# A change to a kernel

A Trainium2 kernel in raw Bass. Each change is traced through the code before it is run; then its result is given, and at the end why.

## The inputs

From the reference program:

~~~python
kernel_name = 'mk_xattn_seq_d4_seqx_r8_eb9bf3'
~~~

The reference program's inputs, by name, type and shape:

~~~text
x: float32 [8, 100, 256]
ctx_1024: float32 [8, 1444, 128]
pos_1xS: int32 [1, 100]
mask_BxS2_bk0: bool [8, 1444]
mask_BxS_ik0: int32 [8, 100]
L0_xattn_ln_q_g: float32 [256]
L0_xattn_ln_q_b: float32 [256]
L0_xattn_Wq: float32 [256, 1024]
L0_xattn_Wkv: float32 [128, 2048]
L0_xattn_Wo: float32 [1024, 256]
L0_xattn_attn_gate: float32 [1]
L0_xattn_ln_ff_g: float32 [256]
L0_xattn_ln_ff_b: float32 [256]
L0_xattn_W1: float32 [256, 1024]
L0_xattn_W2: float32 [1024, 256]
L0_xattn_ff_gate: float32 [1]
L1_xattn_ln_in_w: float32 [256]
L1_xattn_ln_post_attn_w: float32 [256]
L1_xattn_ln_post_cross_w: float32 [256]
L1_xattn_v_qkv: float32 [256, 768]
L1_xattn_l_qkv: float32 [256, 768]
L1_xattn_v_dense: float32 [256, 256]
L1_xattn_l_dense: float32 [256, 256]
L1_xattn_cq_w: float32 [256, 128]
L1_xattn_ckv_w: float32 [128, 256]
L1_xattn_cdense_w: float32 [128, 256]
L1_xattn_v_gate: float32 [256, 688]
L1_xattn_v_up: float32 [256, 688]
L1_xattn_v_down: float32 [688, 256]
L1_xattn_l_gate: float32 [256, 688]
L1_xattn_l_up: float32 [256, 688]
L1_xattn_l_down: float32 [688, 256]
L2_xattn_W_mem: float32 [256, 128]
L2_xattn_W_gate: float32 [256, 512]
L2_xattn_b_gate: float32 [256]
L2_xattn_norm_w: float32 [256]
L3_xattn_W_mem: float32 [256, 128]
L3_xattn_W_gate: float32 [256, 512]
L3_xattn_b_gate: float32 [256]
L3_xattn_norm_w: float32 [256]
~~~

## The kernel

This version passes the check below. Parts that the changes do not touch are left out, as marked.

~~~python
import numpy as np
import concourse.bass as bass
from concourse import mybir
from contextlib import ExitStack
FP32 = mybir.dt.float32
FP32R = mybir.dt.float32r
U8 = mybir.dt.uint8
I32 = mybir.dt.int32
ALU = mybir.AluOpType
ACT = mybir.ActivationFunctionType
AX = mybir.AxisListType
P = 128
B, S, D = 8, 100, 256
T = B * S
HALF = T // 2
C = D // P
SK, DM = 1444, 128
HEADS = 16
DH0 = 64
F0 = 1024
HD1, CHD1 = 16, 8
FF1 = 688
FC1 = -(-FF1 // P)
BIG = 3.0e38
FMAX = 3.4e38
CHUNKS = 12
FULL = 10
TAIL = (SK - FULL * P) // 2
assert FULL * P + 2 * TAIL == SK
def chunk_rows(c):
    return P if c < FULL else TAIL
def chunk_start(c):
    return c * P if c < FULL else FULL * P + (c - FULL) * TAIL
PIECES = [(0, 512), (512, 1024), (1024, SK)]
WIDE = dict(groups=[[128] * 4, [128] * 3, [128] * 3, [128, 128, 64]],
            q_pieces=[(0, 3), (3, 6), (6, 8), (8, 11), (11, 14), (14, 16)],
            tiles=[[c] for c in range(CHUNKS)], ring=3, item_slots=10, rb_slot=8)
NARROW = dict(groups=[[S]], q_pieces=[(0, 1)],
              tiles=[[0, 1, 2, 3], [4, 5, 6, 7], [8, 9], [10, 11]], ring=2, item_slots=3, rb_slot=3)
ATTS = [dict(WIDE, kind=0, c_pieces=2), dict(WIDE, kind=1, c_pieces=1),
        dict(NARROW, kind=2, c_pieces=1), dict(NARROW, kind=3, c_pieces=1)]
def head_at(n):
    return 2 * n if n < HEADS // 2 else 2 * n - HEADS + 1
LEAD = 1024
def batch_counts(a):
    nu = sum(len(g) for g in a["groups"])
    ng, nt, nq = len(a["groups"]), len(a["tiles"]), len(a["q_pieces"])
    return dict(raw_t=16, raw_n=32, raw_m=16 if a["kind"] == 0 else 0, q_in=16,
                t_hi=1, n_hi=1, t_lo=1, n_lo=1, bias=1 if a["kind"] == 0 else 0,
                qbd=1 if a["kind"] == 1 else 0, q_mm=nq, q_hi=nq, q_lo=nq,
                s_mm=3 * nu, s_neg=3 * nu, nmax=nu, p_exp=nu, rden=nu, diag=nu,
                t_mm=ng * nt, pt_hi=ng * nt, pt_lo=ng * nt, pv_mm=ng * nt,
                rb_mm=ng, rb_sb=ng, o_ev=ng, c_mm=a["c_pieces"], c_ev=a["c_pieces"])
COUNTS = [batch_counts(a) for a in ATTS]
STARTED_BY = dict(sync=["raw_t", "raw_n", "raw_m", "q_in"],
# ... lines 56 to 59 left out
def build_layers(nc, ins, out):
    ctx = ExitStack()
    with ctx:
        def sb(name, shape, dt=FP32):
            return ctx.enter_context(nc.sbuf_tensor(name, shape, dt))
        def sem(name):
            return ctx.enter_context(nc.semaphore(name))
# ... lines 67 to 95 left out
        ps = ctx.enter_context(nc.psum_tensor("ps", [P, 8, 512], FP32))
# ... lines 97 to 100 left out
        outT = work[:, 1536:3136]
# ... lines 102 to 126 left out
        wv0 = watt[:, 1024:2048]
        wck = watt[:, 2048:2176]
        wcv = watt[:, 2176:2304]
        wcvh = watt[:, 0:2048].rearrange("p (h n) -> p h n", h=HEADS)
        wmem = watt[:, 0:256].rearrange("p (c n) -> p c n", c=C)
        wmemT = watt[:, 256:512]
        wgate = watt[:, 512:1536].rearrange("p (c n) -> p c n", c=4)
        big8 = big[:, :].rearrange("p (c t) -> p c t", c=8)
# ... lines 135 to 140 left out
        cT = big[:, T:2 * T]
        qbd1 = big[:, 4 * T:6 * T]
        hexp = big[:, 0:12 * HALF].rearrange("p (e c t) -> p e c t", e=2, c=FC1)
        mc = big[:, 0:2 * T].rearrange("p (c t) -> p c t", c=C)
# ... lines 145 to 154 left out
        VEC = {n: k for k, n in enumerate(
            ["ln_q_g", "ln_q_b", "ln_ff_g", "ln_ff_b", "ln_in", "ln_cross", "ln_post", "n2", "n3", "b2", "b3"])}
        def vcol(name, c):
            return vec[:, 2 * VEC[name] + c:2 * VEC[name] + c + 1]
        A = {n: sem(n) for names in STARTED_BY.values() for n in names}
# ... lines 160 to 182 left out
        DENSE = ["q0", "o0", "f1", "f2", "qk", "rt", "vt", "d1", "cq", "cd", "gu", "dn", "g2", "g3"]
# ... lines 184 to 216 left out
        def at(l, name, i, j, k=0):
            n = COUNTS[l][name]
            return i * (2 * n) + (base[l][name] + j * n + k)
        def done(l, name):
            return base[l + 1][name]
        def wait(eng, l, name, i, j, k=0):
            eng.wait_ge(A[name], at(l, name, i, j, k))
        def carry_wait(eng, name):
            eng.sem_inc(passed[name], 1)
        def next_batch(i, j):
            return i, j + 1
        def plan(a, k, nxt):
            groups = a["groups"]
            last = k == len(groups) - 1
            if last and not nxt:
                return []
            ng = 0 if last else k + 1
            items = [("q", x) for x in range(len(a["q_pieces"]))] if last else []
            items += [("s", ng, u, j) for u in range(len(groups[ng])) for j in range(3)]
            n = len(items)
            return [(m * a["item_slots"] // n, it) for m, it in enumerate(items)]
        def unit_index(a, g, u):
            return sum(len(x) for x in a["groups"][:g]) + u
        def unit_col(a, g, u):
            return sum(sum(x) for x in a["groups"][:g]) + sum(a["groups"][g][:u])
        def slot_of(a, g, u, j):
            odd = (g if len(a["groups"]) > 1 else j) % 2
            return 4 * odd + u
        def q_cols(a, x):
            h0, h1 = a["q_pieces"][x]
            return h0 * S, h1 * S
        def q_need(a, col):
            return next(x + 1 for x in range(len(a["q_pieces"])) if q_cols(a, x)[1] >= min(col, q_cols(a, len(a["q_pieces"]) - 1)[1]))
        def s_cols(a):
            return P if a["kind"] < 2 else S
        block = ctx.enter_context(nc.Block())
        @block.sync
        def _(sp):
# ... lines 255 to 257 left out
            for dst, src in [(vec[:, :], ins["vec"]), (ident[:, :], ins["ident"]),
# ... lines 259 to 261 left out
                             (tt_i, ins["tt"].partition_broadcast(P))]:
                sp.dma_start(dst, src).then_inc(load_consts, 16)
            sp.dma_start(wq, ins["wq"]).then_inc(load_w0, 16)
            sp.dma_start(wk0, ins["wk0"]).then_inc(load_w0, 16)
            sp.dma_start(wv0, ins["wv0"]).then_inc(load_w0, 16)
            def attention_loads(l):
                a = ATTS[l]
                with sp.Fori(0, B // 2) as i:
                    for j in range(2):
# ... lines 271 to 280 left out
                        if l == 0:
                            sp.dma_start(qb[:, j, :].rearrange("p (c t) -> p c t", c=8),
                                         big8[:, :, bass.ds(b * S, S)]).then_inc(A["q_in"], 16)
                        elif l == 1:
                            sp.dma_start(qb[:, j, 0:S], cq[:, bass.ds(b * S, S)]).then_inc(A["q_in"], 16)
                        else:
                            sp.dma_start(qb[:, j, 0:2 * S].rearrange("p (c t) -> p c t", c=C),
                                         x[:, :, bass.ds(b * S, S)]).then_inc(A["q_in"], 16)
                        if l == 0:
                            wait(sp, l, "bias", i, j - 1, 1)
# ... lines 291 to 312 left out
            sp.dma_start(causal, ins["causal"]).then_inc(load_rot, 16)
            sp.wait_ge(A["c_mm"], done(0, "c_mm"))
            sp.dma_start(wck, ins["wck"]).then_inc(load_w1att, 16)
            sp.dma_start(wcv, ins["wcv"]).then_inc(load_w1att, 16)
# ... lines 317 to 321 left out
            with sp.Fori(0, B // 2) as i:
                for j in range(2):
                    b = sp.snap(i * 2 + j)
                    sp.wait_ge(sa_ctt, i * 2 + (LEAD + j - 1))
                    carry_wait(sp, "loads")
                    sp.dma_start(qkb[:, j, :, :], qk[:, :, bass.ds(b * S, S)]).then_inc(sa_in[j], 16)
                    sp.dma_start(vb[:, j, :], vtok[:, bass.ds(b, 1), :].rearrange("p o d -> p (o d)"))\
                      .then_inc(sa_in[j], 16)
# ... lines 330 to 358 left out
        def _(pe):
# ... lines 360 to 362 left out
            def bank(t, m):
                return ps[:, 4 * t + m % 4, 0:HALF]
            def half(ap, t):
                return ap[:, t * HALF:(t + 1) * HALF]
# ... lines 367 to 382 left out
            def dense(name, tiles, operands, ready):
                for t in range(2):
                    ready(t)
                    for m in range(tiles):
                        if m >= 4:
                            pe.wait_ge(ev[name], t * tiles + m - 3)
                        ops = operands(t, m)
                        rows = ops[0][0].shape[1]
                        for n, (w, v) in enumerate(ops):
                            last = pe.matmul(bank(t, m)[0:rows, :], w, v, start=n == 0, stop=n == len(ops) - 1)
                        last.then_inc(mm[name], 1)
            def attention(l):
                a = ATTS[l]
                groups, tiles, ring = a["groups"], a["tiles"], a["ring"]
                nu = sum(len(g) for g in groups)
                nq, nt, ngr = len(a["q_pieces"]), len(tiles), len(groups)
                def q_piece(i, j, xq):
                    p = j % 2
                    c0, c1 = q_cols(a, xq)
                    if xq < 3:
                        wait(pe, l, "s_neg", i, j - 1, 3 * nu - 3 + xq + 1)
                    else:
                        wait(pe, l, "q_lo", i, j, xq - 2)
                    if l == 1:
                        wait(pe, l, "qbd", i, j, 1)
                    elif xq == 0:
                        wait(pe, l, "q_in", i, j, 16)
                    dst = ps[:, xq % 3, :]
                    if l == 0:
                        h0, h1 = a["q_pieces"][xq]
                        for n in range(h0, h1):
                            h = head_at(n)
                            r = DH0 * (h % 2)
                            last = pe.matmul(dst[:, (n - h0) * S:(n - h0 + 1) * S], wk0[r:r + DH0, h // 2, :],
                                             qb[r:r + DH0, p, (h // 2) * S:(h // 2 + 1) * S], start=True, stop=True)
                    elif l == 1:
                        last = pe.matmul(dst[:, 0:c1 - c0], wck, qbd1[:, c0:c1], start=True, stop=True)
                    else:
                        for c in range(C):
                            last = pe.matmul(dst[:, 0:S], wmem[:, c, :], qb[:, p, c * S:(c + 1) * S],
                                             start=c == 0, stop=c == C - 1)
                    last.then_inc(A["q_mm"], 1)
                def s_piece(i, j, g, u, jj):
                    p = j % 2
                    n = 3 * unit_index(a, g, u) + jj
                    col = unit_col(a, g, u)
                    m = s_cols(a)
                    if jj == 0:
                        wait(pe, l, "q_lo", i, j, q_need(a, col + m))
                    if n == 0:
                        wait(pe, l, "t_lo", i, j, 1)
                    if n < 3:
                        if nq == 1 and n > 0:
                            wait(pe, l, "s_neg", i, j - 1, 3 * nu - 3 + n + 1)
                        else:
                            wait(pe, l, "q_lo", i, j, nq if nq == 1 else nq - 3 + n + 1)
                    else:
                        wait(pe, l, "s_neg", i, j, n - 2)
                    k0, k1 = PIECES[jj]
                    dst = ps[0:m, jj, 0:k1 - k0]
                    for r, (w, v) in enumerate([(qhi, thi), (qhi, tlo), (qlo, thi)]):
                        last = pe.matmul(dst, w[:, p, col:col + m], v[:, p, k0:k1], start=r == 0, stop=r == 2)
                    last.then_inc(A["s_mm"], 1)
                def t_tile(i, j, k, c):
                    tt = k * nt + c
                    if c == 0:
                        wait(pe, l, "p_exp", i, j, unit_index(a, k, len(groups[k]) - 1) + 1)
                    wait(pe, l, "pt_lo", i, j, tt - ring + 1)
                    dst = ps[:, 3 + tt % ring, :]
                    off = 0
                    for ch in tiles[c]:
                        kr, ks = chunk_rows(ch), chunk_start(ch)
                        for u, rows in enumerate(groups[k]):
                            src = wide[0:rows, slot_of(a, k, u, j), ks:ks + kr]
                            last = pe.transpose(dst[0:kr, off:off + rows], src, ident[0:rows, 0:rows])
                            off += rows
                    last.then_inc(A["t_mm"], 1)
                def pv_tile(i, j, k, c):
                    p = j % 2
                    tt = k * nt + c
                    if c == 0:
                        wait(pe, l, "n_lo", i, j, 1)
                        wait(pe, l, "o_ev", i, j, k)
                    wait(pe, l, "pt_lo", i, j, tt + 1)
                    w = sum(groups[k])
                    for n, ch in enumerate(tiles[c]):
                        kr = chunk_rows(ch)
                        for r, (lh, rh) in enumerate([(nhi, pthi), (nhi, ptlo), (nlo, pthi)]):
                            last = pe.matmul(ps[:, 6, 0:w], lh[0:kr, p, ch, :],
                                             rh[0:kr, tt % ring, n * w:(n + 1) * w],
                                             start=ch == 0 and r == 0, stop=ch == CHUNKS - 1 and r == 2)
                    last.then_inc(A["pv_mm"], 1)
                def rb(i, j, k):
                    wait(pe, l, "diag", i, j, unit_index(a, k, len(groups[k]) - 1) + 1)
                    if k == 0:
                        wait(pe, l, "c_ev", i, j, 0)
                    else:
                        wait(pe, l, "rb_sb", i, j, k)
                    off = 0
                    for u, rows in enumerate(groups[k]):
                        last = pe.matmul(ps[:, 7, off:off + rows], ones[0:rows, :], diag[0:rows, u, 0:rows],
                                         start=True, stop=True)
                        off += rows
                    last.then_inc(A["rb_mm"], 1)
                def c_stage(i, j):
                    wait(pe, l, "o_ev", i, j, ngr)
                    for xc_ in range(a["c_pieces"]):
                        if xc_ == 0:
                            wait(pe, l, "rb_sb", i, j, ngr)
                        else:
                            wait(pe, l, "c_ev", i, j, xc_)
                        if l == 0:
                            for h in range(8 * xc_, 8 * xc_ + 8):
                                r, c = DH0 * (h % 2), (h // 2 - 4 * xc_) * S
                                n = next(n for n in range(HEADS) if head_at(n) == h)
                                last = pe.matmul(ps[r:r + DH0, 7, c:c + S], wv0[:, h * DH0:(h + 1) * DH0],
                                                 outT[:, n * S:(n + 1) * S], start=True, stop=True)
                        elif l == 1:
                            for h in range(HEADS):
                                last = pe.matmul(ps[:, 7, 0:S], wcvh[:, h, :], outT[:, h * S:(h + 1) * S],
                                                 start=h == 0, stop=h == HEADS - 1)
                        else:
                            for c in range(C):
                                last = pe.matmul(ps[:, 7, c * S:(c + 1) * S], wmemT[:, c * P:(c + 1) * P],
                                                 outT[:, 0:S], start=True, stop=True)
                        last.then_inc(A["c_mm"], 1)
                def item(i, j, it):
                    if it[0] == "q":
                        q_piece(i, j, it[1])
                    else:
                        s_piece(i, j, *it[1:])
                def step(i, j, k, nxt):
                    last = k == ngr - 1
                    items = plan(a, k, nxt)
                    for s in range(nt + 2):
                        if s < nt:
                            t_tile(i, j, k, s)
                        for at_slot, it in items:
                            if at_slot == s:
                                item(*(next_batch(i, j) if last else (i, j)), it)
                        if s >= 2:
                            pv_tile(i, j, k, s - 2)
                        if s == a["rb_slot"]:
                            rb(i, j, k)
                    if last:
                        c_stage(i, j)
                for xq in range(nq):
                    q_piece(0, 0, xq)
                for u in range(len(groups[0])):
                    for jj in range(3):
                        s_piece(0, 0, 0, u, jj)
                with pe.Fori(0, B // 2 - 1) as i:
                    for j in range(2):
                        for k in range(ngr):
                            step(i, j, k, True)
                for j in range(2):
                    for k in range(ngr):
                        step(B // 2 - 1, j, k, j == 0)
            pe.wait_ge(pos_ok, 5)
            for n in range(2):
                last = pe.matmul(ps[:, 7, n * S:(n + 1) * S], postab[:, n * P:(n + 1) * P], onehot, start=True, stop=True)
            last.then_inc(cossin_mm, 1)
            norm(0, True)
            def ready(t):
                pe.wait_ge(norm_ok, 2 * t + 2)
                if t == 0:
                    pe.wait_ge(load_w0, 48)
                    pe.wait_ge(cossin_ok, 1)
# ... lines 551 to 553 left out
            def ready(t):
                pe.wait_ge(A["c_ev"], done(0, "c_ev"))
                pe.wait_ge(load_wo, 16)
            dense("o0", 2, lambda t, m: [(wo[:, c, m * P:(m + 1) * P], half(big8[:, c, :], t)) for c in range(8)], ready)
            norm(1, True)
            def ready(t):
                pe.wait_ge(norm_ok, 4 + 2 * t + 2)
                pe.wait_ge(load_w12, 32)
            dense("f1", 8, lambda t, m: [(w1[:, c, m * P:(m + 1) * P], half(xn[:, c, :], t)) for c in range(C)], ready)
            def ready(t):
                pe.wait_ge(ev["f1"], 8 * t + 8)
            dense("f2", 2, lambda t, m: [(w2[:, c, m * P:(m + 1) * P], half(big8[:, c, :], t)) for c in range(8)], ready)
            norm(2, False)
            def experts(w, t, m, n=P):
                return [(w[:, e, c, m * P:m * P + n], half(xe[:, e, c, :], t)) for e in range(2) for c in range(C)]
            def ready(t):
                pe.wait_ge(xe_l, t + 1)
                pe.wait_ge(load_qkv, 48)
# ... lines 572 to 580 left out
            def ready(t):
                pe.wait_ge(ev["vt"], 4 * t + 4)
                pe.wait_ge(load_rot, 32)
            dense("rt", 4, lambda t, m: [(rot, half(qk[:, m, :], t))], ready)
            def sa_scores(i, j):
                p = j % 2
                pe.wait_ge(sa_kbd, i * 2 + (LEAD + j + 1))
                for n in range(4):
                    pe.wait_ge(sa_m, i * 8 + (LEAD + 4 * (j - 1) + n + 1))
                    last = pe.matmul(ps[0:S, n, 0:4 * S], qkb[:, p, n // 2, :], kbd[:, p, 4 * n:4 * n + 4, :],
                                     start=True, stop=True)
                    last.then_inc(sa_s, 1)
# ... lines 593 to 620 left out
            def ready(t):
                pe.wait_ge(xe_l, 2 + t + 1)
                pe.wait_ge(load_d1, 32)
            dense("d1", 2, lambda t, m: experts(wdn1, t, m), ready)
            norm(3, False)
            def ready(t):
                pe.wait_ge(norm_ok, 12 + 2 * t + 2)
# ... lines 628 to 632 left out
            def ready(t):
                pe.wait_ge(A["c_ev"], done(1, "c_ev"))
                pe.wait_ge(load_cd, 16)
            dense("cd", 2, lambda t, m: [(wcd[:, m * P:(m + 1) * P], half(cT, t))], ready)
# ... lines 637 to 662 left out
            for l in (2, 3):
# ... lines 664 to 670 left out
                def ready(t):
                    pe.wait_ge(A["c_ev"], done(l, "c_ev"))
                dense(name, 2, lambda t, m: [(wgate[:, n, m * P:(m + 1) * P], half((x if n < 2 else mc)[:, n % 2, :], t))
                                             for n in range(4)], ready)
                norm(l + 3, False)
        @block.scalar
        def _(act):
# ... lines 678 to 682 left out
            def bank(t, m):
                return ps[:, 4 * t + m % 4, 0:HALF]
            def tok(ap, t):
                return ap[:, :, t * HALF:(t + 1) * HALF]
# ... lines 687 to 700 left out
            def x_ready(n, t):
                if n == 2:
                    act.wait_ge(ev["f2"], 2 * t + 2)
                elif n == 3:
                    act.wait_ge(ev["d1"], 2 * t + 2)
                elif n == 4:
                    act.wait_ge(ev["cd"], 2 * t + 2)
                else:
                    act.wait_ge(fuse, 4 * (n - 5) + 2 * t + 2)
            def attention(l):
                a = ATTS[l]
                groups, tiles, ring = a["groups"], a["tiles"], a["ring"]
                nt, ngr = len(tiles), len(groups)
                scale = 1.0 if l < 2 else D ** -0.5
                def q_hi(i, j, xq):
                    wait(act, l, "q_mm", i, j, xq + 1)
                    c0, c1 = q_cols(a, xq)
                    act.activation(qhi[:, j % 2, c0:c1], ps[:, xq % 3, 0:c1 - c0], ACT.Copy, scale=scale)\
                       .then_inc(A["q_hi"], 1)
                def p_exp(i, j, g, u):
                    s = slot_of(a, g, u, j)
                    m = s_cols(a)
                    wait(act, l, "nmax", i, j, unit_index(a, g, u) + 1)
                    act.activation(wide[0:m, s, :], wide[0:m, s, :], ACT.Exp, bias=negmax[0:m, s:s + 1], scale=-1.0,
                                   accum_out=den[0:m, s:s + 1]).then_inc(A["p_exp"], 1)
                def pt_hi(i, j, k, c):
                    tt = k * nt + c
                    kr = chunk_rows(tiles[c][0])
                    w = sum(groups[k]) * len(tiles[c])
                    wait(act, l, "pv_mm", i, j, tt - ring + 1)
                    wait(act, l, "t_mm", i, j, tt + 1)
                    act.activation(pthi[0:kr, tt % ring, 0:w], ps[0:kr, 3 + tt % ring, 0:w], ACT.Copy)\
                       .then_inc(A["pt_hi"], 1)
                def rb_out(i, j, k):
                    g_par = (k if ngr > 1 else j) % 2
                    w = sum(groups[k])
                    wait(act, l, "o_ev", i, j, k - 1)
                    wait(act, l, "rb_mm", i, j, k + 1)
                    act.activation(rbc[:, g_par, 0:w], ps[:, 7, 0:w], ACT.Copy).then_inc(A["rb_sb"], 1)
                def c_out(i, j):
                    b = i * 2 + j
                    for xq in range(a["c_pieces"]):
                        wait(act, l, "c_mm", i, j, xq + 1)
                        if l == 0:
                            dst, w = big8[:, 4 * xq:4 * xq + 4, bass.ds(b * S, S)], 4
                        elif l == 1:
                            dst, w = cT[:, bass.ds(b * S, S)].unsqueeze(1), 1
                        else:
                            dst, w = mc[:, :, bass.ds(b * S, S)], 2
                        act.activation(dst, ps[:, 7, 0:w * S].rearrange("p (c t) -> p c t", c=w), ACT.Copy)\
                           .then_inc(A["c_ev"], 1)
                def step(i, j, k, nxt):
                    last = k == ngr - 1
                    items = plan(a, k, nxt)
                    bi = next_batch(i, j) if last else (i, j)
                    for s in range(nt + 2):
                        if s < nt:
                            pt_hi(i, j, k, s)
                        for at_slot, it in items:
                            if at_slot == s and it[0] == "q":
                                q_hi(*bi, it[1])
                        for at_slot, it in items:
                            if at_slot == s - 1 and it[0] == "s" and it[3] == 2:
                                p_exp(*bi, it[1], it[2])
                        if s == a["rb_slot"] + 1:
                            rb_out(i, j, k)
                    if last:
                        c_out(i, j)
                for xq in range(len(a["q_pieces"])):
                    q_hi(0, 0, xq)
                for u in range(len(groups[0])):
                    p_exp(0, 0, 0, u)
                with act.Fori(0, B // 2 - 1) as i:
                    for j in range(2):
                        for k in range(ngr):
                            step(i, j, k, True)
                for j in range(2):
                    for k in range(ngr):
                        step(B // 2 - 1, j, k, j == 0)
            act.wait_ge(load_consts, 16 * 8)
            act.activation(tgate[:, :], tgate[:, :], ACT.Tanh).then_inc(gates_ok, 1)
            act.wait_ge(consts, 1)
            norm(0, True, eps5)
            act.wait_ge(consts, 2)
            for t in range(2):
                for m in range(8):
                    act.wait_ge(mm["q0"], 8 * t + m + 1)
                    act.activation(big8[:, m, t * HALF:(t + 1) * HALF], bank(t, m), ACT.Copy, scale=DH0 ** -0.5)\
                       .then_inc(ev["q0"], 1)
            attention(0)
            norm(1, True, eps5)
            for t in range(2):
                for m in range(8):
                    act.wait_ge(mm["f1"], 8 * t + m + 1)
                    act.activation(big8[:, m, t * HALF:(t + 1) * HALF], bank(t, m), ACT.Gelu).then_inc(ev["f1"], 1)
            norm(2, False, eps6)
            for t in range(2):
                for m in range(4):
                    act.wait_ge(mm["qk"], 4 * t + m + 1)
                    act.activation(qk[:, m, t * HALF:(t + 1) * HALF], bank(t, m), ACT.Copy).then_inc(ev["qk"], 1)
            for b in range(B):
                act.wait_ge(mm["vt"], b + 1)
                act.activation(vtok[:, b, :], ps[0:S, b, 0:D], ACT.Copy).then_inc(ev["vt"], 1)
            def sa_exp(i, j):
                act.wait_ge(sa_sub, i * 2 + (LEAD + j + 1))
                act.activation(sself[:, :, :], sself[:, :, :], ACT.Exp).then_inc(sa_e, 1)
            def sa_rest(i, j):
                for n in range(4):
                    act.wait_ge(sa_t, i * 8 + (4 * j + n + 1))
                    act.activation(ptself[:, 4 * n:4 * n + 4, :], ps[0:S, 4 + n % 2, 0:4 * S]
                                   .rearrange("p (h q) -> p h q", h=4), ACT.Copy).then_inc(sa_pt, 1)
                act.wait_ge(sa_ctt, i * 2 + (LEAD + j + 1))
                act.activation(ctxT[:, :, bass.ds((i * 2 + j) * S, S)],
                               ps[:, 7, 0:2 * S].rearrange("p (c t) -> p c t", c=C), ACT.Copy).then_inc(sa_out, 1)
            with act.Fori(0, B // 2) as i:
                for j in range(2):
# ... lines 817 to 843 left out
        def _(dve):
# ... lines 845 to 849 left out
            def chain(ins):
                steps[0] += 1
                ins.then_inc(norm_step, 1)
                dve.wait_ge(norm_step, steps[0])
            def bank(t, m):
                return ps[:, 4 * t + m % 4, 0:HALF]
            def tok(ap, t):
                return ap[:, :, t * HALF:(t + 1) * HALF]
            def both(ap):
                return ap.unsqueeze(1).to_broadcast([P, C, HALF])
            def norm(n, centre, g, bvec, dst=xn):
                if centre:
                    for t in range(2):
# ... lines 863 to 877 left out
            def residual(name, gcol=None):
                for t in range(2):
                    for m in range(C):
                        dve.wait_ge(mm[name], 2 * t + m + 1)
                        xs = x[:, m, t * HALF:(t + 1) * HALF]
                        if gcol is None:
                            dve.tensor_tensor(xs, bank(t, m), xs, ALU.add).then_inc(ev[name], 1)
                        else:
                            dve.scalar_tensor_tensor(xs, bank(t, m), tgate[:, gcol:gcol + 1], xs, ALU.mult, ALU.add)\
                               .then_inc(ev[name], 1)
            def expert_tokens(n, src, src_ready):
                for t in range(2):
                    src_ready(t)
                    dve.tensor_tensor(tok(xe[:, 0, :, :], t), tok(src, t), both(vm[:, t * HALF:(t + 1) * HALF]), ALU.mult)\
                       .then_inc(xe_v, 1)
            def attention(l):
                a = ATTS[l]
                groups, tiles, ring = a["groups"], a["tiles"], a["ring"]
# ... lines 896 to 898 left out
                def t_hi(i, j):
                    wait(dve, l, "s_mm", i, j - 1, 0)
                    wait(dve, l, "raw_t", i, j, 16)
                    dve.tensor_copy(thi[:, j % 2, :], raw[:, 0:SK]).then_inc(A["t_hi"], 1)
                def n_hi(i, j):
                    wait(dve, l, "pv_mm", i, j - 1, 0)
                    wait(dve, l, "raw_n", i, j, 32)
                    dve.tensor_copy(nhi[:, j % 2, :, :], raw.rearrange("p (c d) -> p c d", c=CHUNKS)).then_inc(A["n_hi"], 1)
                def make_bias(i, j):
                    if l == 0:
                        wait(dve, l, "raw_m", i, j, 16)
                        dve.tensor_scalar(bias[:, j % 2, :], mask_u8, BIG, -BIG, ALU.mult, ALU.add)\
                           .then_inc(A["bias"], 1)
                def q_lo(i, j, xq):
                    c0, c1 = q_cols(a, xq)
                    wait(dve, l, "q_hi", i, j, xq + 1)
                    dve.scalar_tensor_tensor(qlo[:, j % 2, c0:c1], ps[:, xq % 3, 0:c1 - c0], scale,
                                             qhi[:, j % 2, c0:c1].bitcast(FP32), ALU.mult, ALU.subtract)\
                       .then_inc(A["q_lo"], 1)
                def s_neg(i, j, g, u, jj):
                    n = 3 * unit_index(a, g, u) + jj
                    s = slot_of(a, g, u, j)
                    m = s_cols(a)
                    k0, k1 = PIECES[jj]
                    if n == 0 and l > 0 and isinstance(i, int) and i == 0:
                        dve.wait_ge(bias_zero, l)
                    if jj == 0 and u == 0:
                        if n == 0 and l == 0:
                            wait(dve, l, "bias", i, j, 1)
                        wait(dve, l, "t_mm", i, j, (g - 1) * nt)
                    wait(dve, l, "s_mm", i, j, n + 1)
                    carry_wait(dve, "scores")
                    dve.tensor_tensor_reduce(out=wide[0:m, s, k0:k1], in0=ps[0:m, jj, 0:k1 - k0],
                                             in1=bias[0:m, j % 2 if l == 0 else 0, k0:k1], scale=-1.0, scalar=FMAX,
                                             op0=ALU.add, op1=ALU.min, accum_out=negmin3[0:m, s, jj:jj + 1])\
                       .then_inc(A["s_neg"], 1)
                def nmax(i, j, g, u):
                    s = slot_of(a, g, u, j)
                    m = s_cols(a)
                    wait(dve, l, "s_neg", i, j, 3 * unit_index(a, g, u) + 3)
                    dve.tensor_reduce(negmax[0:m, s:s + 1], negmin3[0:m, s, :], AX.X, ALU.min).then_inc(A["nmax"], 1)
                def rden(i, j, g, u):
                    s = slot_of(a, g, u, j)
                    m = s_cols(a)
                    wait(dve, l, "p_exp", i, j, unit_index(a, g, u) + 1)
                    dve.reciprocal(rdn[0:m, s:s + 1], den[0:m, s:s + 1]).then_inc(A["rden"], 1)
                def pt_lo(i, j, k, c):
                    tt = k * nt + c
                    kr = chunk_rows(tiles[c][0])
                    w = sum(groups[k]) * len(tiles[c])
                    wait(dve, l, "pt_hi", i, j, tt + 1)
                    dve.tensor_tensor(ptlo[0:kr, tt % ring, 0:w], ps[0:kr, 3 + tt % ring, 0:w],
                                      pthi[0:kr, tt % ring, 0:w].bitcast(FP32), ALU.subtract).then_inc(A["pt_lo"], 1)
                def o_ev(i, j, k):
                    g_par = (k if ngr > 1 else j) % 2
                    w = sum(groups[k])
                    c0 = unit_col(a, k, 0)
                    if k == 0:
                        wait(dve, l, "c_mm", i, j, 0)
                    wait(dve, l, "rb_sb", i, j, k + 1)
                    wait(dve, l, "pv_mm", i, j, (k + 1) * nt)
                    dve.tensor_tensor(outT[:, c0:c0 + w], ps[:, 6, 0:w], rbc[:, g_par, 0:w], ALU.mult)\
                       .then_inc(A["o_ev"], 1)
                def step(i, j, k, nxt):
                    last = k == ngr - 1
                    items = plan(a, k, nxt)
                    bi = next_batch(i, j) if last else (i, j)
                    nb = next_batch(i, j)
                    for s in range(nt + 2):
                        for at_slot, it in items:
                            if at_slot == s:
                                if it[0] == "q":
                                    q_lo(*bi, it[1])
                                else:
                                    s_neg(*bi, *it[1:])
                                    if it[3] == 2:
                                        nmax(*bi, it[1], it[2])
                        if s < nt:
                            pt_lo(i, j, k, s)
                        for at_slot, it in items:
                            if at_slot == s - 2 and it[0] == "s" and it[3] == 2:
                                rden(*bi, it[1], it[2])
                        if nxt and ngr > 1:
                            if k == 0 and s == 3:
                                t_hi(*nb)
                            if k == 1 and s == 3:
                                n_hi(*nb)
                            if k == 1 and s == 6:
                                make_bias(*nb)
                    for at_slot, it in items:
                        if at_slot > nt - 1 and it[0] == "s" and it[3] == 2:
                            rden(*bi, it[1], it[2])
                    o_ev(i, j, k)
                def step_narrow(i, j, nxt):
                    nb = next_batch(i, j)
                    if nxt:
                        t_hi(*nb)
                    step(i, j, 0, nxt)
                    if nxt:
                        n_hi(*nb)
# ... lines 999 to 1032 left out
            for t in range(2):
                for m in range(4):
# ... lines 1035 to 1046 left out
                    if m < 2:
                        chain(dve.tensor_tensor(q4, q4, r4, ALU.add))
                        dve.tensor_scalar(q4, q4, HD1 ** -0.5, None, ALU.mult).then_inc(rope, 1)
                    else:
                        dve.tensor_tensor(q4, q4, r4, ALU.add).then_inc(rope, 1)
            def sa_soft(i, j):
                for n in range(4):
# ... lines 1054 to 1056 left out
                    dve.tensor_tensor(sself[:, 4 * n:4 * n + 4, :],
                                      ps[0:S, n, 0:4 * S].rearrange("p (h q) -> p h q", h=4),
                                      causal.unsqueeze(1).to_broadcast([S, 4, S]), ALU.add).then_inc(sa_m, 1)
                dve.wait_ge(sa_m, i * 8 + (LEAD + 4 * j + 4))
                dve.tensor_reduce(smax, sself[:, :, :], AX.X, ALU.max).then_inc(sa_x, 1)
# ... lines 1062 to 1064 left out
            def sa_norm(i, j):
                dve.wait_ge(sa_e, i * 2 + (LEAD + j + 1))
                dve.tensor_reduce(ssum, sself[:, :, :], AX.X, ALU.add).then_inc(sa_den, 1)
                dve.wait_ge(sa_den, i * 4 + (LEAD + 2 * j + 1))
                dve.reciprocal(srec, ssum).then_inc(sa_den, 1)
                dve.wait_ge(sa_den, i * 4 + (LEAD + 2 * j + 2))
                dve.wait_ge(sa_ctt, i * 2 + (LEAD + j))
                dve.wait_ge(sa_c, i * 2 + (j + 1))
                dve.tensor_tensor(ctok.rearrange("p (h d) -> p h d", h=HEADS),
                                  ps[0:S, 6, 0:D].rearrange("p (h d) -> p h d", h=HEADS),
                                  srec.unsqueeze(2).to_broadcast([S, HEADS, HD1]), ALU.mult).then_inc(sa_ct, 1)
# ... lines 1076 to 1115 left out
        def _(pool):
# ... lines 1117 to 1134 left out
            pool.wait_ge(pos_ok, 4)
            pool.tensor_scalar(onehot, pos_f[0:S, :], vec[0:S, 22:23], None, ALU.is_equal).then_inc(pos_ok, 1)
            pool.tensor_scalar(tt_one.rearrange("p b s -> p (b s)"), tt_i, 1.0, None, ALU.is_equal).then_inc(vm_step, 1)
            pool.wait_ge(vm_step, 1)
            pool.tensor_tensor(vm[:, :].rearrange("p (b s) -> p b s", b=B)[:, :, 0:S - 1],
                               tt_one[:, :, 0:S - 1], tt_one[:, :, 1:S], ALU.mult).then_inc(consts, 1)
            def tok(ap, t):
                return ap[:, :, t * HALF:(t + 1) * HALF]
            def expert_tokens(n, src):
                for t in range(2):
                    pool.wait_ge(xe_v, 2 * n + t + 1)
                    pool.tensor_tensor(tok(xe[:, 1, :, :], t), tok(src, t), tok(xe[:, 0, :, :], t), ALU.subtract)\
                        .then_inc(xe_l, 1)
            def attention(l):
# ... lines 1149 to 1151 left out
                def t_lo(i, j):
                    wait(pool, l, "t_hi", i, j, 1)
                    pool.tensor_tensor(tlo[:, j % 2, :], raw[:, 0:SK], thi[:, j % 2, :].bitcast(FP32), ALU.subtract)\
                        .then_inc(A["t_lo"], 1)
                def n_lo(i, j):
                    wait(pool, l, "n_hi", i, j, 1)
                    pool.tensor_tensor(nlo[:, j % 2, :, :], raw.rearrange("p (c d) -> p c d", c=CHUNKS),
                                       nhi[:, j % 2, :, :].bitcast(FP32), ALU.subtract).then_inc(A["n_lo"], 1)
                def make_qbd(i, j):
                    if l == 1:
                        wait(pool, l, "q_mm", i, j, 0)
                        wait(pool, l, "q_in", i, j, 16)
                        pool.tensor_tensor(qbd1.rearrange("p (h q) -> p h q", h=HEADS),
                                           qb[:, j % 2, 0:S].unsqueeze(1).to_broadcast([P, HEADS, S]),
                                           hmask16[:, :].unsqueeze(2).to_broadcast([P, HEADS, S]), ALU.mult)\
                            .then_inc(A["qbd"], 1)
                def make_diag(i, j, g, u):
                    s = slot_of(a, g, u, j)
                    m = s_cols(a)
                    if u == 0:
                        wait(pool, l, "rb_mm", i, j, g)
                    wait(pool, l, "rden", i, j, unit_index(a, g, u) + 1)
                    pool.tensor_tensor(diag[0:m, u, 0:m], ident[0:m, 0:m], rdn[0:m, s:s + 1].to_broadcast([m, m]),
                                       ALU.mult).then_inc(A["diag"], 1)
                def step(i, j, k, nxt):
                    last = k == ngr - 1
                    if nxt and k == 0:
                        t_lo(*next_batch(i, j))
                    if nxt and k == 2:
                        make_qbd(*next_batch(i, j))
                    for _, it in plan(a, k, nxt):
                        if it[0] == "s" and it[3] == 2:
                            make_diag(*(next_batch(i, j) if last else (i, j)), it[1], it[2])
                    if nxt and k == min(1, ngr - 1):
                        n_lo(*next_batch(i, j))
                make_qbd(0, 0)
                t_lo(0, 0)
                n_lo(0, 0)
# ... lines 1190 to 1200 left out
            def make_kbd(i, j):
                pool.wait_ge(sa_in[j], i * 32 + 32)
                for c in range(C):
                    ins_ = pool.tensor_tensor(kbd[:, j, 8 * c:8 * c + 8, :],
                                              qkb[:, j, 2 + c, :].unsqueeze(1).to_broadcast([P, 8, S]),
                                              hmask8[:, :].unsqueeze(2).to_broadcast([P, 8, S]), ALU.mult)
                ins_.then_inc(sa_kbd, 1)
# ... lines 1208 to 1214 left out
            pool.tensor_copy(watt[:, 0:16 * (P + CHD1)].rearrange("p (h n) -> p h n", h=HEADS)[:, :, 0:CHD1],
                             wcv.rearrange("p (h d) -> p h d", h=HEADS)).then_inc(wcv_ok, 1)
            pool.wait_ge(ev["cq"], 2)
            pool.memset(bias[:, 0, :], 0.0).then_inc(bias_zero, 1)
# ... lines 1219 to 1240 left out
def _columns(v):
    return v.reshape(C, P).T
def _chunks(w):
    return w.reshape(-1, P, w.shape[1]).transpose(1, 0, 2)
# ... lines 1245 to 1257 left out
def kernel(**inputs):
# ... lines 1259 to 1281 left out
        wmemT=np.stack([g[f"L{n}_xattn_W_mem"].T for n in (2, 3)]),
# ... lines 1283 to 1286 left out
    for n, v in arrays.items():
        maps["in_" + n] = np.ascontiguousarray(v)
        aps[n] = nc.dram_tensor("in_" + n, v.shape, mybir.dt.from_np(v.dtype), kind="ExternalInput").ap()
    out = nc.dram_tensor("out_xT", (P, C, T), FP32, kind="ExternalOutput").ap()
# ... lines 1291 to 1295 left out
~~~

## The check

Each version is built for the chip and then run in the instruction-level simulator with its race detector on. The run must end, and the outputs must be finite and agree with the reference within bounds. A version can fail by a data race, a semaphore race, a deadlock, NaN or inf, wrong values, a read of memory that it has not written, or a refusal by the build. The simulator fills memory that was never written with NaN and refuses most reads of bytes that still belong to an earlier tile.

## Change 1, to the kernel above

~~~diff
--- before.py
+++ after.py
@@ -34,9 +34,9 @@
 PIECES = [(0, 512), (512, 1024), (1024, SK)]
 WIDE = dict(groups=[[128] * 4, [128] * 3, [128] * 3, [128, 128, 64]],
             q_pieces=[(0, 3), (3, 6), (6, 8), (8, 11), (11, 14), (14, 16)],
-            tiles=[[c] for c in range(CHUNKS)], ring=3, item_slots=10, rb_slot=8)
+            tiles=[[c] for c in range(CHUNKS)], ring=3, item_slots=9, c_slot=3, rb_slot=8)
 NARROW = dict(groups=[[S]], q_pieces=[(0, 1)],
-              tiles=[[0, 1, 2, 3], [4, 5, 6, 7], [8, 9], [10, 11]], ring=2, item_slots=3, rb_slot=3)
+              tiles=[[0, 1, 2, 3], [4, 5, 6, 7], [8, 9], [10, 11]], ring=2, item_slots=3, c_slot=1, rb_slot=3)
 ATTS = [dict(WIDE, kind=0, c_pieces=2), dict(WIDE, kind=1, c_pieces=1),
         dict(NARROW, kind=2, c_pieces=1), dict(NARROW, kind=3, c_pieces=1)]
 def head_at(n):
@@ -228,11 +228,13 @@
         def plan(a, k, nxt):
             groups = a["groups"]
             last = k == len(groups) - 1
-            if last and not nxt:
-                return []
             ng = 0 if last else k + 1
-            items = [("q", x) for x in range(len(a["q_pieces"]))] if last else []
-            items += [("s", ng, u, j) for u in range(len(groups[ng])) for j in range(3)]
+            items = [("s", ng, u, j) for u in range(len(groups[ng])) for j in range(3)] if nxt or not last else []
+            q_items = [("q", x) for x in range(len(a["q_pieces"]))] if nxt else []
+            if last and len(groups) == 1:
+                items = q_items + items
+            elif k == len(groups) - 2:
+                items += q_items
             n = len(items)
             return [(m * a["item_slots"] // n, it) for m, it in enumerate(items)]
         def unit_index(a, g, u):
@@ -511,7 +513,7 @@
                         q_piece(i, j, it[1])
                     else:
                         s_piece(i, j, *it[1:])
-                def step(i, j, k, nxt):
+                def step(i, j, k, nxt, before=None):
                     last = k == ngr - 1
                     items = plan(a, k, nxt)
                     for s in range(nt + 2):
@@ -519,25 +521,30 @@
                             t_tile(i, j, k, s)
                         for at_slot, it in items:
                             if at_slot == s:
-                                item(*(next_batch(i, j) if last else (i, j)), it)
+                                item(*(next_batch(i, j) if last or it[0] == "q" else (i, j)), it)
                         if s >= 2:
                             pv_tile(i, j, k, s - 2)
+                        if s == a["c_slot"] and before is not None:
+                            c_stage(*before)
                         if s == a["rb_slot"]:
                             rb(i, j, k)
-                    if last:
-                        c_stage(i, j)
                 for xq in range(nq):
                     q_piece(0, 0, xq)
                 for u in range(len(groups[0])):
                     for jj in range(3):
                         s_piece(0, 0, 0, u, jj)
+                step(0, 0, 0, True)
                 with pe.Fori(0, B // 2 - 1) as i:
                     for j in range(2):
-                        for k in range(ngr):
+                        for k in range(1, ngr):
                             step(i, j, k, True)
+                        step(i, j + 1, 0, True, before=(i, j))
                 for j in range(2):
-                    for k in range(ngr):
+                    for k in range(1, ngr):
                         step(B // 2 - 1, j, k, j == 0)
+                    if j == 0:
+                        step(B // 2 - 1, 1, 0, False, before=(B // 2 - 1, 0))
+                c_stage(B // 2 - 1, 1)
             pe.wait_ge(pos_ok, 5)
             for n in range(2):
                 last = pe.matmul(ps[:, 7, n * S:(n + 1) * S], postab[:, n * P:(n + 1) * P], onehot, start=True, stop=True)
@@ -749,7 +756,7 @@
                             dst, w = mc[:, :, bass.ds(b * S, S)], 2
                         act.activation(dst, ps[:, 7, 0:w * S].rearrange("p (c t) -> p c t", c=w), ACT.Copy)\
                            .then_inc(A["c_ev"], 1)
-                def step(i, j, k, nxt):
+                def step(i, j, k, nxt, before=None):
                     last = k == ngr - 1
                     items = plan(a, k, nxt)
                     bi = next_batch(i, j) if last else (i, j)
@@ -758,25 +765,30 @@
                             pt_hi(i, j, k, s)
                         for at_slot, it in items:
                             if at_slot == s and it[0] == "q":
-                                q_hi(*bi, it[1])
+                                q_hi(*next_batch(i, j), it[1])
                         for at_slot, it in items:
                             if at_slot == s - 1 and it[0] == "s" and it[3] == 2:
                                 p_exp(*bi, it[1], it[2])
+                        if s == a["c_slot"] + 1 and before is not None:
+                            c_out(*before)
                         if s == a["rb_slot"] + 1:
                             rb_out(i, j, k)
-                    if last:
-                        c_out(i, j)
                 for xq in range(len(a["q_pieces"])):
                     q_hi(0, 0, xq)
                 for u in range(len(groups[0])):
                     p_exp(0, 0, 0, u)
+                step(0, 0, 0, True)
                 with act.Fori(0, B // 2 - 1) as i:
                     for j in range(2):
-                        for k in range(ngr):
+                        for k in range(1, ngr):
                             step(i, j, k, True)
+                        step(i, j + 1, 0, True, before=(i, j))
                 for j in range(2):
-                    for k in range(ngr):
+                    for k in range(1, ngr):
                         step(B // 2 - 1, j, k, j == 0)
+                    if j == 0:
+                        step(B // 2 - 1, 1, 0, False, before=(B // 2 - 1, 0))
+                c_out(B // 2 - 1, 1)
             act.wait_ge(load_consts, 16 * 8)
             act.activation(tgate[:, :], tgate[:, :], ACT.Tanh).then_inc(gates_ok, 1)
             act.wait_ge(consts, 1)
@@ -968,7 +980,7 @@
                         for at_slot, it in items:
                             if at_slot == s:
                                 if it[0] == "q":
-                                    q_lo(*bi, it[1])
+                                    q_lo(*nb, it[1])
                                 else:
                                     s_neg(*bi, *it[1:])
                                     if it[3] == 2:
@@ -1177,7 +1189,7 @@
                     last = k == ngr - 1
                     if nxt and k == 0:
                         t_lo(*next_batch(i, j))
-                    if nxt and k == 2:
+                    if nxt and k == 1:
                         make_qbd(*next_batch(i, j))
                     for _, it in plan(a, k, nxt):
                         if it[0] == "s" and it[3] == 2:
~~~

### Trace

1. Hunks, in order.
- Constants: WIDE `item_slots` 10→9, new `c_slot=3`; NARROW gets `c_slot=1`.
- `plan`: the q items of the next batch leave the last group and join group index `len(groups)-2`; NARROW keeps them in its only group.
- PE `step`: gains `before`; the batch of a "q" item is always the next one; `c_stage(*before)` sits at slot `c_slot` instead of after the last group (bank 7, `outT`, `c_mm`).
- PE driver: `step(0,0,0,True)` peeled, loops over k from 1, then k=0 of the next batch with `before`, and a closing `c_stage`.
- ACT `step` and driver: `q_hi` uses `next_batch`; `c_out(*before)` at slot `c_slot+1` (bank 7, `c_ev`); same rotation.
- DVE: `q_lo(*nb, ...)`.
- Pool: `make_qbd` at k==1 rather than k==2 (`qbd1`, `qbd`).

2. `plan` by hand for WIDE (groups of 4, 3, 3, 3 units). k=0 gives 9 s items, k=1 gives 9, k=2 gives 9 s and 6 q items at slots m*9//15 = 0,0,1,1,2,3,3,4,4,5,6,6,7,7,8; k=3 with `nxt` gives 12 s items at slots up to 8, and without `nxt` it has n=0 and an empty list, so no division happens. NARROW has one group: q first, then three s items when `nxt`; otherwise empty. `k == len(groups)-2` is -1 there and never met. The lists are shared by all engines, so their orders agree.

3. Does q moved into k=2 overwrite a score bank (0..2) still in use? `q_piece` for xq<3 waits `wait(pe, l, "s_neg", i, j - 1, 3 * nu - 3 + xq + 1)` with the next batch, so nu=13 gives 37, 38, 39 of the current batch. Those are the three pieces of unit 12, on banks 0, 1, 2, and they precede the q items in the same list on PE and DVE. For xq≥3 the wait is on `q_lo` xq-2, whose bank is the same modulo 3, and `q_lo` itself follows `q_hi`. In k=3 the first s pieces of the next batch wait `q_lo` 4, 5, 6. The banks are ordered.

4. `qhi`/`qlo` are indexed by batch parity. While group 3 of batch 0 reads parity 0, q of batch 1 writes parity 1. For batch 2, parity 0 is rewritten after `q_mm`, which followed s_neg 37 of batch 1, and all scores of batch 0 came before. Closed.

5. Can the q items stall within a k=2 slot? PE at slot s does `t_tile(s)` first; ACT does `pt_hi(s)` then `q_hi`; DVE does items, then `pt_lo(s)`. `q_lo` of slot s needs `q_hi` of slot s, which needs `t_tile(s)`, already issued by PE, and `pv_tile(s-3)`, issued in PE's slot s-1. `pv_tile(s-3)` needs `pt_lo(s-3)`, earlier in DVE's order. There is no cycle.

6. Pool: `make_qbd(next)` at k==1 waits `q_mm` for all six pieces of the current batch, which were made in the prior batch's k=2 (or the prologue). `qbd1` is single, and that wait covers its last reader. It also waits `q_in` of the next batch; the load order in `attention_loads` is partly left out, so its relation to `n_lo` is not settled here. PE's q at k=2 waits `qbd`, which Pool reaches after the group 1 diags made with k=0 data.

7. Rotation of the drivers: PE runs (0,0,0), then for i=0..2 and j=0,1: k=1..3 of (i,j), then k=0 of (i,j+1). At i=2, j=1 that is (2,2), batch 6, and `at` gives 2*2n+2n, equal to (3,0). `j % 2` gives parity 0. The tail runs batch 6 k=1..3, batch 7 k=0 with `before=(3,0)`, batch 7 k=1..3, then the last `c_stage`. ACT has the same sequence. NARROW has an empty range(1,1), and each batch occurs once. The counts are complete.

8. `outT` and bank 7 after the move. `o_ev` of the next batch's group 0 waits `c_mm` at the batch boundary, so `outT` is not overwritten before `c_stage` reads it. `rb` for k=0 waits `c_ev` at the boundary, in PE slot 8, after slot 3. `c_stage` waits `rb_sb` 4 and `o_ev` 4 of the old batch, produced in the old k=3 by ACT slot 9 and at the end of DVE's step. No write overlap appears.

9. Does `c_stage` inside slot 3 wait on something that ACT does only after a later PE instruction? Layer 0 has `c_pieces=2`. In `c_stage(0,0)`, run from `step(0,1,0,True,before=(0,0))`, piece 0 waits `rb_sb`, runs eight matmuls and increments `c_mm`. Piece 1 then executes `wait(pe, l, "c_ev", i, j, xc_)` with xc_=1: the first `c_ev` increment of batch 0, value base+1. PE runs no later instruction until it is met. By that point PE has issued `t_tile` 0..3 of batch 1, so `t_mm` stands at 4 into that batch.

10. Who increments `c_ev`? Above the base, only ACT's `c_out`. It stands at `if s == a["c_slot"] + 1 and before is not None:`, so s=4. In that same pass of the loop, `if s < nt: pt_hi(i, j, k, s)` comes first, with s=4<12. `pt_hi(0,1,0,4)` has tt=4 and executes `wait(act, l, "t_mm", i, j, tt + 1)`: five `t_mm` increments of batch 1. The fifth is `t_tile(0,1,0,4)`, issued by PE at slot 4, after `c_stage` at slot 3.

11. The cycle: PE holds at `c_ev` base+1 before `t_tile(4)`; ACT holds at `t_mm` 5 before `c_out`. Could another instruction supply either? Above the base, `t_mm` is incremented only in `t_tile` on PE; `c_ev` only in `c_out` on ACT. Is ACT able to run `c_out` early? The Trainium skill's PSUM page states that ScalarE's queue is strict FIFO, and its TensorE page says that only LDWEIGHTS is pulled ahead while matmuls stay in order; `t_tile(4)` cannot pass the wait. In the earlier code both `c_stage` and `c_out` stood after the slot loop, with all of that group's `t_tile` and `pt_hi` calls already issued, so the same wait was met by the adjacent `c_out`.

12. Remaining places: layers 1 to 3 have `c_pieces=1`, so the wait on `c_ev` inside `c_stage` is not executed; there PE goes on to the next `t_tile`, and ACT reaches `c_out`. NARROW at c_slot 1: PE slot 1, ACT slot 2 after `pt_hi(2)`, no cycle. Only layer 0 is stopped, and it runs first of the four.

13. Weighing: no race or early fault was found in batch 0 of layer 0, whose k=0..3 run through. The first slot 3 with `before` set, in batch 1, k=0, closes a two-engine cycle on every schedule: PE on the second c piece, ACT on `pt_hi` 4. DVE and Pool then starve as well. The forecast is a deadlock. The unseen load order in `attention_loads` is a lesser doubt, and layer 1 is never reached.

Verdict before the run: it deadlocks (chance of passing: 3 in 100).

### Result

The version deadlocked.

~~~text
DeadlockException: Deadlock detected!
simulate(): machine quiescent with 41 timeline(s) still parked — deadlock:
  core 0 I-114: parked on SemWait { wait: SyncWait { sync_type: semaphore, id: 114, ant_name: Some("n_lo"), wait_mode: sem_ge_reg, wait_value: None, wait_reg: Some("SP_tmp_103") }, receive_overhead_ns: 0 }
  core 0 I-11628: parked on SemWait { wait: SyncWait { sync_type: semaphore, id: 123, ant_name: Some("s_mm"), wait_mode: sem_ge_reg, wait_value: None, wait_reg: Some("DVE_tmp_11625") }, receive_overhead_ns: 11 }
  core 0 I-1492: parked on SemWait { wait: SyncWait { sync_type: semaphore, id: 121, ant_name: Some("c_ev"), wait_mode: sem_ge_reg, wait_value: None, wait_reg: Some("PE_tmp_1489") }, receive_overhead_ns: 29 }
[cut]
~~~

## Trying a fix

Steps 9 to 11 of the trace found this fault: PE's parked `c_ev` wait is the one before the second piece in `c_stage`, while ACT, whose entry is cut, stands at `pt_hi` 4 before `c_out`. The `s_mm` and `n_lo` waits are starved. ACT must reach `c_out` before `pt_hi` 4.

~~~diff
--- before.py
+++ after.py
@@ -770,5 +770,5 @@
                             if at_slot == s - 1 and it[0] == "s" and it[3] == 2:
                                 p_exp(*bi, it[1], it[2])
-                        if s == a["c_slot"] + 1 and before is not None:
+                        if s == a["c_slot"] and before is not None:
                             c_out(*before)
                         if s == a["rb_slot"] + 1:
~~~

In slot 3 ACT's `pt_hi` needs `t_mm` 4 and `pv_mm` 1, both issued by PE before `c_stage`; the `p_exp` there uses a score from slot 2. `c_out` can then answer each piece. NARROW pairs both in slot 1. No count or buffer changes. The new risk is small; what remains is a hidden fault after batch 0, above all in the moved q items or `make_qbd`, whose load order is left out. Chance of passing: 91 in 100.

The patched version passed the check.

The run confirms that the one-line move ends the deadlock and that no other fault shows in simulation; the patched version was not run on a chip. It cures the fault and keeps the change whole. In every layer it gives up only the order with `pt_hi` of the next slot ahead of `c_out`. "ACT must reach `c_out` before `pt_hi` 4" holds only while PE's `c_stage` stays in slot 3: by the printed order, moving it to slot 4, behind `t_tile(i, j, k, s)`, would mend it too, untested. That `n_lo` is starved rests on left-out lines.

## Why change 1 failed

The deciding rule is in the code: each wait's only increment sits behind the other engine's wait. In the original, `c_stage` and `c_out` both followed the slot loop, so every `t_tile` and `pt_hi` of the group was already issued.

A chip would hang too: the Trainium skill's PSUM page makes ScalarE strict FIFO and keeps matmuls in order.

The trace in hindsight. Steps 9 to 11 decided it, and they hold. Also recounted: the slots of the 15 items at k=2, s_neg 37 to 39, batch 6 written as (2,2), and `t_mm` 4 at slot 3. Step 6 left a doubt on the partly left out `attention_loads`; the failing run does not settle it, but the patched version keeps `make_qbd` at k==1 and passes. Step 12's clearing of layers 1 to 3 was not reached in the failing version; the patched version runs them, with `c_out` one slot earlier.

To carry over. When a stage with a produce-evacuate-produce wait inside it is moved into a software-pipelined loop, check for each piece that the evacuating engine can reach its increment without needing anything the producing engine issues after its own wait.
